# A change to a kernel

A Trainium2 kernel in raw Bass. Each change is traced through the code before it is run; then its result is given, and at the end why.

## The inputs

The reference program's inputs, by name, type and shape:

~~~text
L0_attn_a_x: float32 [2, 1024, 256]
L0_attn_a_wq: float32 [256, 256]
L0_attn_a_wk: float32 [256, 64]
L0_attn_a_wv: float32 [256, 64]
L0_attn_a_wo: float32 [256, 256]
L0_attn_b_Wq: float32 [256, 256]
L0_attn_b_bq: float32 [256]
L0_attn_b_Wk: float32 [256, 256]
L0_attn_b_bk: float32 [256]
L0_attn_b_Wv: float32 [256, 256]
L0_attn_b_bv: float32 [256]
L0_attn_b_Wo: float32 [256, 256]
L0_attn_b_bo: float32 [256]
L0_ffn_w_gate_up: float32 [2048, 256]
L0_ffn_w_down: float32 [256, 1024]
~~~

## The kernel

This version passes the check below. Parts that the changes do not touch are left out, as marked.

~~~python
from collections import namedtuple
from contextlib import ExitStack
import concourse.bass as bass
from concourse import mybir
F32 = mybir.dt.float32
F32R = mybir.dt.float32r
BF16 = mybir.dt.bfloat16
ALU = mybir.AluOpType
ACT = mybir.ActivationFunctionType
AX_X = mybir.AxisListType.X
ds = bass.ds
P = 128
BATCH, SEQ, DIM = 2, 1024, 256
TILES = BATCH * SEQ // P
KC = DIM // P
CHUNK = 4
CHUNKS = TILES // CHUNK
NT = CHUNK * P
# ... lines 19 to 23 left out
PARTS = 3
QB = SEQ // P
# ... lines 26 to 30 left out
MROW = 96
# ... lines 32 to 38 left out
    a.heads, a.kv, a.bias = heads, kv_heads, bias
# ... lines 40 to 43 left out
    a.nqk = (heads + kv_heads) * d
    a.nv = kv_heads * d
    a.row = PARTS * d
    a.blocks = -(-(heads + kv_heads) * a.row // P)
    a.batches = 1 if a.blocks <= 8 else 2
# ... lines 49 to 69 left out
UNITS = max_units()
# ... lines 71 to 79 left out
def wait(eng, sem, value):
    if not isinstance(value, int) or value > 0:
        eng.wait_ge(sem, value)
def past(eng, sem, count):
    eng.wait_ge(sem, count + 1)
def open_counts(eng, *counts):
    for sem in counts:
        eng.nop().then_inc(sem, 1)
def hybrid_layer(nc, x_in, wq_a, wk_a, wv_a, wo_a, wq_b, bq_b, wk_b, bk_b, wv_b, bv_b, wo_b, bo_b,
                 w_gate_up, w_down, rope, out):
    A = attention_shapes(32, 8, False)
    B = attention_shapes(16, 16, True)
# ... lines 92 to 96 left out
    with ExitStack() as ctx:
        def sb(name, shape, dt=F32):
            return ctx.enter_context(nc.sbuf_tensor(name, shape, dt))
# ... lines 100 to 102 left out
        PS = ctx.enter_context(nc.psum_tensor("PS", [P, 8, NT], F32))
        PSB = PS[:, :, :].bitcast(BF16)
# ... lines 105 to 115 left out
        w_gu = w_ffn[:, 0:2 * KC * INTER].rearrange("p (k n) -> p k n", k=KC)
        w_dn = w_ffn[:, 2 * KC * INTER:].rearrange("p (m n) -> p m n", m=MC)
        bias_qkv = sb("bias_qkv", [P, 3 * DIM])
        bias_out = sb("bias_out", [P, DIM])
        rope_sb = sb("rope_sb", [P, QB, 2 * A.d])
        ident = sb("ident", [P, P])
        ident_b = sb("ident_b", [P, P], BF16)
        mask_b = sb("mask_b", [P, P], BF16)
        v_st = sb("v_st", [P, QB, HG, 32])
        mx = sb("mx", [P, 2, QB, HG])
        neg_rest = sb("neg_rest", [P, QB, HG])
        neg_m = sb("neg_m", [P, PARTS, HG, QB], BF16)
        mT = sb("mT", [PARTS * HG * QB, P], BF16)
        o_sb = sb("o_sb", [P, NT])
        rden = sb("rden", [P, 4, HG, 1])
        raw_b = sb("raw_b", [P, 4, KC, DIM])
# ... lines 132 to 137 stand in the diff
            def att_sb(name, shape, dt=F32):
                return attention_ctx.enter_context(nc.sbuf_tensor(name, shape, dt))
            QT = att_sb("QT", [P, 3, HG * SEQ], BF16)
            KT = att_sb("KT", [P, 3, HG * SEQ], BF16)
            v_all = att_sb("v_all", [P, TILES, DIM])
            attn_mem = att_sb("attn_mem", [P, TILES * DIM])
            work = att_sb("work", [P, 3 * HG * NT])
        attn = attn_mem[:, :].rearrange("p (t n) -> p t n", t=TILES)
        parts_T = attn_mem[:, 0:B.blocks * NT // 2].bitcast(BF16).rearrange("p (b t) -> p b t", b=B.blocks)
        PT = work[:, :].rearrange("p (s h q) -> p s h q", s=3, h=HG)
        raw_gu = work[:, 0:16 * DIM].rearrange("p (o n) -> p o n", o=16)
        raw_dn = work[:, 16 * DIM:16 * DIM + 2 * INTER].rearrange("p (o n) -> p o n", o=2)
        w_split = [sb("w_high", [P, 3 * KC * INTER], F32R), sb("w_low", [P, 3 * KC * INTER], F32R)]
        xnT_split = [sb("xnT_high", [P, KC, NT], F32R), sb("xnT_low", [P, KC, NT], F32R)]
        h_split = [sb("h_high", [P, MC, NT], F32R), sb("h_low", [P, MC, NT], F32R)]
        gate_sb = sb("gate_sb", [P, 2, NT])
        h_sb = sb("h_sb", [P, 2, NT])
        w_gu_split = [w[:, 0:2 * KC * INTER].rearrange("p (k n) -> p k n", k=KC) for w in w_split]
        w_dn_split = [w[:, 2 * KC * INTER:3 * KC * INTER].rearrange("p (m n) -> p m n", m=MC) for w in w_split]
        WEIGHT_BANKS_OF = [[raw_gu[:, o + i, k * P:(k + 1) * P] for i in range(4)]
                           for k in range(KC) for o in range(0, 2 * INTER // P, 4)]
        WEIGHT_BANKS_TO = [w_gu[:, k, o * P:(o + 4) * P] for k in range(KC) for o in range(0, 2 * INTER // P, 4)]
        WEIGHT_BANKS_OF += [[raw_dn[:, o, (m + i) * P:(m + i + 1) * P] for i in range(2) for o in range(KC)]
                            for m in range(0, MC, 2)]
        WEIGHT_BANKS_TO += [w_dn[:, m:m + 2, :].rearrange("p m n -> p (m n)") for m in range(0, MC, 2)]
# ... lines 163 to 171 stand in the diff
        ATT = {L: sems(f"att_{L}", att_names) for L in "ab"}
        WO = {L: sems(f"wo_{L}", "split_high split_low at_ready t_ready atT_ready y_ready bias_added x_added") for L in "ab"}
        FFN = [sems(f"ffn{n}", "xn_ready xt_ready x_high x_low gu_ready silu_done h_ready h_high h_low y_ready x_added")
               for n in range(2)]
        s_out = sems("out", "stored")
        block = ctx.enter_context(nc.Block())
        @block.sync
        def _(sp):
            for c in range(CHUNKS):
                wait(sp, s_in.x, 16 * c)
                sp.dma_start(x[:, c * CHUNK:(c + 1) * CHUNK, :],
# ... lines 183 to 193 stand in the diff
                    wait(sp, s.st_ready, 2 * STEPS * (g - 2))
                    wait(sp, s.loaded, 16 * L.loads * g)
                    q_src = scratch[ds(j * (HG * L.row), HG * L.row), ds(seq * SEQ, SEQ)]
                    q_src = q_src.rearrange("(h r) t -> r h t", h=HG)
                    k_src = scratch[ds(j * (L.kh * L.row) + L.heads * L.row, L.kh * L.row), ds(seq * SEQ, SEQ)]
                    k_src = k_src.rearrange("(h r) t -> r h t", h=L.kh)
                    for part, n, row in L.q_runs:
                        dst = QT[row:row + n * L.d, ds(g % 3, 1), :].rearrange("p x (h t) -> p (x h) t", h=HG)
                        sp.dma_start(dst, q_src[part * L.d:(part + n) * L.d, :, :]).then_inc(s.loaded, 16)
                    for part, n, row in L.k_runs:
                        for r in range(n):
                            dst = KT[row + r * L.d:row + (r + 1) * L.d, ds(g % 3, 1), 0:L.kh * SEQ]
                            sp.dma_start(dst.rearrange("p x (h t) -> p (x h) t", h=L.kh),
                                         k_src[part * L.d:(part + 1) * L.d, :, :]).then_inc(s.loaded, 16)
                def load_max(g):
                    sp.wait_ge(s.mT_copied, g + 1)
                    sp.dma_start(scratch_m, mT[:, :]).then_inc(s.m_stored, 16)
                    sp.wait_ge(s.m_stored, g * 16 + 16)
                    sp.dma_start(QT[MROW:MROW + PARTS, ds(g % 3, 1), :].rearrange("p x n -> p (x n)"),
                                 scratch_m.rearrange("(r x) t -> r (x t)", r=PARTS)).then_inc(s.m_loaded, 16)
                def group(g, second=True):
# ... lines 215 to 221 stand in the diff
                load(0)
                load(1)
                load_max(0)
                group(0)
                with sp.Fori(1, L.groups - 2) as g:
                    group(g)
# ... lines 228 to 232 left out
            with sp.Fori(0, CHUNKS) as c:
                past(sp, FFN[1].x_added, c * CHUNK + CHUNK)
                sp.dma_start(out_rows[:, ds(c * CHUNK, CHUNK), :], x[:, ds(c * CHUNK, CHUNK), :])\
                    .then_inc(s_out.stored, 16)
            sp.wait_ge(s_out.stored, 16 * CHUNKS)
        @block.gpsimd
        def _(pool):
            nc.gpsimd.memset(ident[:, :], 1.0).then_inc(s_in.zero, 1)
# ... lines 241 to 247 left out
            nc.gpsimd.tensor_copy(ident_b[:, :], ident[:, :]).then_inc(s_in.const, 1)
# ... lines 249 to 252 left out
            nc.gpsimd.memset(KT[MROW:MROW + PARTS, :, :], 1.0).then_inc(s_in.ones, 1)
# ... lines 254 to 271 left out
            nc.gpsimd.memset(KT[MROW:MROW + PARTS, :, :], 1.0).then_inc(s_in.padded_again, 1)
            attention(B, ATT["b"])
        @block.scalar
        def _(act):
            for dst, src in ((w_qkv_a[:, :, 0:A.nq], wq_a), (w_qkv_a[:, :, A.nq:A.nqk], wk_a),
                             (w_qkv_a[:, :, A.nqk:A.nqk + A.nv], wv_a)):
                act.dma_start(dst, src.rearrange("(k p) n -> p k n", p=P)).then_inc(s_in.wa, 16)
            act.dma_start(rope_sb[:, :, :], rope.rearrange("(t p) n -> p t n", p=P)).then_inc(s_in.rope, 16)
            act.dma_start(raw_gu, w_gate_up.rearrange("(o p) n -> p o n", p=P)).then_inc(s_in.wgu, 16)
            act.dma_start(raw_dn, w_down.rearrange("(o p) n -> p o n", p=P)).then_inc(s_in.wgu, 16)
            for n, w in enumerate((wq_b, wk_b, wv_b, wo_b)):
                act.dma_start(raw_b[:, n, :, :], w.rearrange("(o p) n -> p o n", p=P)).then_inc(s_in.wb, 16)
            for n, b in enumerate((bq_b, bk_b, bv_b)):
                act.dma_start(bias_qkv[:, n * DIM:(n + 1) * DIM], b.partition_broadcast(P)).then_inc(s_in.bias, 16)
            act.dma_start(bias_out[:, :], bo_b.partition_broadcast(P)).then_inc(s_in.bias, 16)
            def spread_of(ln):
                act.wait_ge(ln.aggregated, TILES)
# ... lines 289 to 320 stand in the diff
                    src = PS[:, n % 4, :]
                    if len(dst.shape) == 3:
                        src = src.rearrange("p (k c) -> p k c", k=KC)
                    nc.scalar.activation(dst, src, ACT.Copy).then_inc(s_in.raw_copied, 1)
            def attention(L, s):
                def copy_o(g, c):
                    wait(act, s.pv_done, STEPS * g + (4, STEPS)[c])
                    wait(act, s.ot_ready, 2 * g + c)
                    nc.scalar.activation(o_sb[:, :], PS[:, 6, :], ACT.Copy).then_inc(s.o_copied, 1)
                def copy_mT(g):
                    wait(act, s.mT_ready, g + 1)
                    wait(act, s.m_loaded, 16 * g)
                    nc.scalar.activation(mT[:, :], PSB[0:PARTS * HG * QB, 7, 0:P], ACT.Copy).then_inc(s.mT_copied, 1)
                def group(g, first=False, last=False):
                    for step, (c, j) in enumerate(CHUNK_STEP):
                        off = max(0, j - 4 * c) * P
                        wait(act, s.pv_done, STEPS * g + step - 2)
                        for half in range(2):
                            wait(act, s.st_ready, 2 * STEPS * g + 2 * step + half + 1)
# ... lines 340 to 354 left out
            def out_projection(s, att, L):
                act.wait_ge(att.normed, 2 * L.groups)
                with act.Fori(0, CHUNKS) as c:
                    past(act, s.t_ready, c * CHUNK)
                    for u in range(CHUNK):
                        nc.scalar.activation(xn[:, u, :], attn[:, ds(c * CHUNK + u, 1), :].rearrange("p x n -> p (x n)"),
                                             ACT.Copy).then_inc(s.at_ready, 1)
# ... lines 362 to 364 left out
            def feed_forward(f):
# ... lines 366 to 373 left out
                def chunk(c, last=False):
                    for m in range(MC):
                        act.wait_ge(f.gu_ready, MC * c + m + 1)
                        past(act, f.h_ready, MC * c + max(0, m - 1))
                        nc.scalar.activation(gate_sb[:, m % 2, :], PS[:, 2 + 2 * (m % 2), :],
                                             ACT.Silu).then_inc(f.silu_done, 1)
                        if m > 0:
                            h_high(c, m - 1)
                    h_high(c, MC - 1)
                    if not last:
                        x_high(c + 1)
# ... lines 385 to 402 left out
        def _(dve):
            nc.vector.memset(eps[:, :], EPS).then_inc(s_in.const, 1)
            nc.vector.memset(parts[:, :, :], 0.0).then_inc(s_in.const, 1)
            for t in range(TILES):
# ... lines 407 to 409 left out
            def norm_factors(ln):
                dve.wait_ge(ln.stats, TILES)
                for t in range(TILES):
                    nc.vector.bn_aggr(mean_var[:, t, :], stats[:, t, :]).then_inc(ln.aggregated, 1)
                dve.wait_ge(ln.spread, 1)
                nc.vector.reciprocal(rstd[:, :], spread[:, :]).then_inc(ln.ready, 1)
                dve.wait_ge(ln.ready, 1)
            def x_tile(t):
                return x[:, ds(t, 1), :].rearrange("p x n -> p (x n)")
            def normed(dst, t):
# ... lines 420 to 487 stand in the diff
                    for n in UNIT_RUNS[run]:
                        i, which, heads, k0, w = UNITS[n]
                        wait(dve, s.s_ready, len(UNITS) * g + n + 1)
                        nc.vector.tensor_reduce(mx[:, which, i, heads[0]:heads[0] + len(heads)],
                                                PS[:, 4 + n % 2, 0:len(heads) * w].rearrange("p (h k) -> p h k", k=w),
                                                axis=AX_X, op=ALU.max).then_inc(s.s_reduced, 1)
                def negate_max(g):
                    wait(dve, s.s_reduced, len(UNITS) * (g + 1))
# ... lines 496 to 498 left out
                    rest = neg_rest[:, :, :].rearrange("p i h -> p h i")
                    wait(dve, s.neg_step, 4 * g + 1)
                    wait(dve, s.mT_ready, g)
                    nc.vector.tensor_scalar(neg_m[:, 0, :, :], m, -1.0, None, ALU.mult).then_inc(s.neg_step, 1)
                    wait(dve, s.neg_step, 4 * g + 2)
                    nc.vector.scalar_tensor_tensor(out=rest, in0=m, scalar=-1.0, in1=neg_m[:, 0, :, :],
                                                   op0=ALU.mult, op1=ALU.subtract).then_inc(s.neg_step, 1)
                    wait(dve, s.neg_step, 4 * g + 3)
                    nc.vector.tensor_copy(neg_m[:, 1, :, :], rest).then_inc(s.neg_step, 1)
                    wait(dve, s.neg_step, 4 * g + 4)
                    nc.vector.tensor_tensor(neg_m[:, 2, :, :], rest, neg_m[:, 1, :, :],
                                            ALU.subtract).then_inc(s.neg_ready, 1)
                def stage_v(g):
                    wait(dve, s.pv_done, STEPS * g)
                    src = v_all[:, ds((g // L.per_seq) * QB, QB), ds((g % L.per_seq) * (L.kh * D), L.kh * D)]
                    nc.vector.tensor_copy(v_st[:, :, 0:L.kh, 0:D],
                                          src.rearrange("p t (h d) -> p t h d", d=D)).then_inc(s.v_staged, 1)
                def normalise(g, c):
                    wait(dve, s.ot_ready, 2 * g + c + 1)
                    o = PS[:, 7, :].rearrange("p (t h r) -> p t h r", t=4, h=HG)
                    wait(dve, s.normed, 2 * g + c)
                    nc.vector.reciprocal(rden[:, :, :, :], o[:, :, :, D:D + 1]).then_inc(s.rden_ready, 1)
                    wait(dve, s.rden_ready, 2 * g + c + 1)
                    dst = attn[:, ds((g // L.per_seq) * QB + 4 * c, 4), ds((g % L.per_seq) * (HG * D), HG * D)]
                    nc.vector.tensor_tensor(dst.rearrange("p t (h d) -> p t h d", d=D), o[:, :, :, 0:D],
                                            rden[:, :, :, :].broadcast_to([P, 4, HG, D]),
                                            ALU.mult).then_inc(s.normed, 1)
                def group(g, first=False, one_ahead=True, two_ahead=True):
                    for step in range(STEPS):
# ... lines 528 to 531 left out
                            reduce_units(g + 2, step + LEAD - STEPS)
                        if step == BEHIND - 1:
                            stage_v(g)
                        if step == 3 and not first:
                            normalise(g - 1, 1)
                        if step == STEPS - LEAD - 1 and one_ahead:
                            negate_max(g + 1)
# ... lines 539 to 545 stand in the diff
                    reduce_units(0, run)
                negate_max(0)
                for run in range(LEAD):
                    reduce_units(1, run)
                group(0, first=True)
                with dve.Fori(1, L.groups - 2) as g:
# ... lines 552 to 555 left out
            def out_projection(s, ln, bias):
                open_counts(dve, s.x_added)
                with dve.Fori(0, CHUNKS) as c:
                    t0 = c * CHUNK
                    past(dve, s.y_ready, t0)
                    for u in range(CHUNK):
# ... lines 562 to 565 left out
                        if bias:
                            nc.vector.tensor_tensor(x_tile(t0 + u), x_tile(t0 + u), bias_out[:, :],
                                                    ALU.add).then_inc(s.bias_added, 1)
                    for i in range(SPLITS):
                        dve.wait_ge(s.split_high, c * SPLITS + i + 1)
                        piece = ds(c * (SPLITS * NT) + i * NT, NT)
                        nc.vector.tensor_tensor(w_split[1][:, piece], w_ffn[:, piece], w_split[0][:, piece].bitcast(F32),
                                                ALU.subtract).then_inc(s.split_low, 1)
                    for u in range(CHUNK):
                        past(dve, s.y_ready, t0 + u + 1)
                        if bias:
                            dve.wait_ge(s.bias_added, t0 + u + 1)
                        nc.vector.tensor_tensor(x_tile(t0 + u), x_tile(t0 + u), PS[:, 4 + u, 0:DIM],
                                                ALU.add).then_inc(s.x_added, 1)
                    for u in range(CHUNK):
                        past(dve, s.x_added, t0 + u + 1)
                        nc.vector.bn_stats(stats[:, ds(t0 + u, 1), :].rearrange("p x n -> p (x n)"),
                                           x_tile(t0 + u)).then_inc(ln.stats, 1)
            def feed_forward(f, ln):
                open_counts(dve, f.h_ready, f.h_low, f.x_low, f.x_added)
                def norm(c, u):
                    wait(dve, f.xt_ready, KC * c)
                    normed(xn[:, u, :], c * CHUNK + u).then_inc(f.xn_ready, 1)
# ... lines 589 to 597 left out
                def chunk(c, last=False):
                    for m in range(MC):
                        dve.wait_ge(f.silu_done, MC * c + m + 1)
                        past(dve, f.h_low, MC * c + max(0, m - 1))
                        nc.vector.tensor_tensor(h_sb[:, m % 2, :], gate_sb[:, m % 2, :], PS[:, 3 + 2 * (m % 2), :],
                                                ALU.mult).then_inc(f.h_ready, 1)
                        if m > 0:
                            h_low(c, m - 1)
                        if 0 < m <= CHUNK and not last:
                            norm(c + 1, m - 1)
                    h_low(c, MC - 1)
                    if not last:
                        x_low(c + 1)
                    for u in range(CHUNK):
                        t = c * CHUNK + u
                        past(dve, f.y_ready, t + 1)
                        nc.vector.tensor_tensor(x_tile(t), x_tile(t), PS[:, 6 + u % 2, 0:DIM],
                                                ALU.add).then_inc(f.x_added, 1)
                        if ln is not None:
                            past(dve, f.x_added, t + 1)
                            nc.vector.bn_stats(stats[:, ds(t, 1), :].rearrange("p x n -> p (x n)"),
                                               x_tile(t)).then_inc(ln.stats, 1)
# ... lines 620 to 633 left out
            dve.wait_ge(s_in.bias, 64)
            qkv(B, QKV["b"])
            attention(B, ATT["b"], QKV["b"])
            out_projection(WO["b"], LN[3], True)
            norm_factors(LN[3])
            feed_forward(FFN[1], None)
        @block.tensor
        def _(pe):
            pe.wait_ge(s_in.const, 4)
# ... lines 643 to 687 stand in the diff
                for n, blocks in enumerate(WEIGHT_BANKS_OF):
                    wait(pe, s_in.raw_copied, n - 3)
                    for i, src in enumerate(blocks):
                        last = nc.tensor.transpose(PS[:, n % 4, i * P:(i + 1) * P], src, ident[:, :])
                    last.then_inc(s_in.raw_T, 1)
            def attention(L, s, q):
                def QTg(g):
                    return QT[:, ds(g % 3, 1), :].rearrange("p x n -> p (x n)")
                def KTg(g):
                    return KT[:, ds(g % 3, 1), :].rearrange("p x n -> p (x n)")
                def k_head(h):
                    return h if L.kh > 1 else 0
                def scores(g, units):
                    qt, kt = QTg(g), KTg(g)
                    for n in units:
                        if n == 0:
                            wait(pe, s.loaded, 16 * L.loads * (g + 1))
                        i, which, heads, k0, w = UNITS[n]
                        wait(pe, s.s_reduced, len(UNITS) * g + n - 1)
                        for x0, h in enumerate(heads):
# ... lines 708 to 710 left out
                            last = nc.tensor.matmul(dst, qt[0:MROW, h * SEQ + i * P:h * SEQ + (i + 1) * P],
                                                    kt[0:MROW, kcol:kcol + w], start=True, stop=not diagonal)
                            if diagonal:
                                last = nc.tensor.matmul(dst[:, w - P:w], ident_b[:, :], mask_b[:, :],
                                                        start=False, stop=True)
                        last.then_inc(s.s_ready, 1)
                def scores_T(g, step, half):
# ... lines 718 to 720 left out
                    if step == 0 and half == 0:
                        wait(pe, s.m_loaded, 16 * (g + 1))
                    wait(pe, s.exp_done, 2 * STEPS * g + 2 * step + half - 1)
                    for h in (2 * half, 2 * half + 1):
                        kcol, qcol = k_head(h) * SEQ + j * P, h * SEQ + c * NT
                        last = nc.tensor.matmul(PS[:, h, off:NT], kt[:, kcol:kcol + P], qt[:, qcol + off:qcol + NT],
                                                start=True, stop=True)
                    last.then_inc(s.st_ready, 1)
                def weigh(g, step):
# ... lines 730 to 737 left out
                    else:
                        wait(pe, s.exp_done, 2 * STEPS * g + 2 * step + 2)
                    for h in range(HG):
                        last = nc.tensor.matmul(PS[32 * h:32 * (h + 1), 6, off:NT], v_st[:, j, k_head(h), :],
                                                PT[:, step % 3, h, off:NT], start=(j == 0), stop=(j == 4 * c + 3))
                    last.then_inc(s.pv_done, 1)
                def transpose_o(g, c):
                    wait(pe, s.o_copied, 2 * g + c + 1)
                    if c == 0:
                        wait(pe, s.normed, 2 * g)
                    elif isinstance(g, int) and g == L.groups - 1:
                        wait(pe, s.normed, 2 * g + 1)
                    else:
                        wait(pe, s.mT_copied, g + 2)
                    for i in range(4):
                        last = nc.tensor.transpose(PS[:, 7, i * P:(i + 1) * P], o_sb[:, i * P:(i + 1) * P], ident[:, :])
                    last.then_inc(s.ot_ready, 1)
                def transpose_max(g):
                    wait(pe, s.neg_ready, g + 1)
                    wait(pe, s.normed, 2 * g - 1)
                    nc.tensor.transpose(PSB[0:PARTS * HG * QB, 7, 0:P], neg_m[:, :, :, :].rearrange("p r h i -> p (r h i)"),
                                        ident_b[:, :]).then_inc(s.mT_ready, 1)
                def group(g, first=False, one_ahead=True, two_ahead=True):
                    for step in range(STEPS):
# ... lines 762 to 771 left out
                        elif not first:
                            weigh(g - 1, step - BEHIND + STEPS)
                        scores(ahead, units[2:])
                        if step == 2 and not first:
                            transpose_o(g - 1, 1)
                        if step == 6:
# ... lines 778 to 784 stand in the diff
                transpose_max(0)
                for run in range(LEAD):
                    scores(1, UNIT_RUNS[run])
                group(0, first=True)
                with pe.Fori(1, L.groups - 2) as g:
                    group(g)
# ... lines 791 to 795 left out
            def out_projection(s, w):
                open_counts(pe, s.t_ready, s.y_ready)
                with pe.Fori(0, CHUNKS) as c:
                    t0 = c * CHUNK
                    for u in range(CHUNK):
                        pe.wait_ge(s.at_ready, t0 + u + 1)
                        nc.tensor.transpose(PS[:, u, 0:P], xn[:, u, 0:P], ident[:, :])
                        nc.tensor.transpose(PS[:, u, P:DIM], xn[:, u, P:DIM], ident[:, :]).then_inc(s.t_ready, 1)
                    past(pe, s.x_added, t0)
                    for u in range(CHUNK):
                        pe.wait_ge(s.atT_ready, t0 + u + 1)
                        for k in range(KC):
                            last = nc.tensor.matmul(PS[:, 4 + u, 0:DIM], xnT[:, k, u * P:(u + 1) * P], w[:, k, :],
                                                    start=(k == 0), stop=(k == KC - 1))
                        last.then_inc(s.y_ready, 1)
            def feed_forward(f, wo):
# ... lines 812 to 816 left out
                def transpose_x(c):
                    past(pe, f.x_low, KC * c)
                    for k in range(KC):
                        for u in range(CHUNK):
                            if k == 0:
                                pe.wait_ge(f.xn_ready, CHUNK * c + u + 1)
                            last = nc.tensor.transpose(PS[:, k, u * P:(u + 1) * P], xn[:, u, k * P:(k + 1) * P],
                                                       ident[:, :])
                        last.then_inc(f.xt_ready, 1)
                def gate_up(c):
                    for m in range(MC):
                        past(pe, f.h_ready, MC * c + max(0, m - 1))
                        for half in range(2):
                            col = half * INTER + m * P
                            for k in range(KC):
                                if m == 0 and half == 0:
                                    past(pe, f.x_low, KC * c + k + 1)
                                last = split_products([w[:, k, col:col + P] for w in w_gu_split],
# ... lines 835 to 837 left out
                def down(c):
                    for u in range(CHUNK):
                        past(pe, f.x_added, CHUNK * c + max(0, u - 1))
                        for m in range(MC):
                            if u == 0:
                                past(pe, f.h_low, MC * c + m + 1)
                            last = split_products([h[:, m, u * P:(u + 1) * P] for h in h_split],
# ... lines 845 to 867 left out
def _rope_table(seq, d, theta=10000.0):
# ... lines 869 to 871 left out
    cos, sin = np.cos(phase), np.sin(phase)
# ... lines 873 to 886 left out
~~~

## The check

Each version is built for the chip and then run in the instruction-level simulator with its race detector on. The run must end, and the outputs must be finite and agree with the reference within bounds. A version can fail by a data race, a semaphore race, a deadlock, NaN or inf, wrong values, a read of memory that it has not written, or a refusal by the build. The simulator fills memory that was never written with NaN and refuses most reads of bytes that still belong to an earlier tile.

## Change 1, to the kernel above

~~~diff
--- before.py
+++ after.py
@@ -132,6 +132,7 @@
         xn = sb("xn", [P, CHUNK, DIM])
         xnT = sb("xnT", [P, KC, NT])
         qk = sb("qk", [P, 2, 2 * DIM])
+        qk_rest = sb("qk_rest", [P, 2, 2 * DIM])
         qk_rot = sb("qk_rot", [P, A.nqk])
         parts = sb("parts", [P, 2, B.blocks * P], BF16)
         with ExitStack() as attention_ctx:
@@ -163,9 +164,14 @@
         WEIGHT_BANKS_OF += [[raw_b[:, n, o, k * P:(k + 1) * P] for k in range(KC) for o in range(KC)]
                             for n in range(4)]
         WEIGHT_BANKS_TO += [w_qkv_b[:, :, n * DIM:(n + 1) * DIM] for n in range(3)] + [w_out_b[:, :, :]]
+        def by_head(L, buffer, u):
+            return buffer[:, u % 2, 0:L.nqk].rearrange("p (h d) -> p h d", d=L.d)
+        def part(L, u):
+            return parts[:, u % 2, 0:(L.heads + L.kv) * L.row].rearrange("p (h r d) -> p h r d", r=PARTS, d=L.d)
         s_in = sems("start", "x wa rope wb wgu bias zero const pad ones padded_again raw_T raw_copied")
         LN = [sems(f"ln{n}", "stats aggregated spread ready") for n in range(4)]
-        qkv_names = "xn_ready xt_ready xnT_ready qkv_ready qk_read v_read rotated own parts_ready pt_ready pt_copied stored"
+        qkv_names = ("xn_ready xt_ready xnT_ready qkv_ready qk_read v_read own rotated part0 rest part1 parts_ready "
+                     "pt_ready pt_copied stored_even stored_odd")
         att_names = ("loaded m_stored m_loaded s_ready s_reduced st_ready exp_done masked pv_done v_staged o_copied "
                      "ot_ready rden_ready normed neg_step neg_ready mT_ready mT_copied")
         QKV = {L: sems(f"qkv_{L}", qkv_names) for L in "ab"}
@@ -183,11 +189,13 @@
                              x_rows[:, c * CHUNK:(c + 1) * CHUNK, :]).then_inc(s_in.x, 16)
             sp.dma_start(w_out_a[:, :, :], wo_a.rearrange("(k p) n -> p k n", p=P)).then_inc(s_in.wa, 16)
             def store_parts(L, q, scratch):
-                open_counts(sp, q.stored)
+                open_counts(sp, q.stored_even, q.stored_odd)
                 rows = scratch.rearrange("(b p) t -> p b t", p=P)
                 with sp.Fori(0, CHUNKS) as c:
-                    past(sp, q.pt_copied, c * (CHUNK * L.batches) + CHUNK * L.batches)
-                    sp.dma_start(rows[:, :, ds(c * NT, NT)], parts_T[:, 0:L.blocks, :]).then_inc(q.stored, 16)
+                    for half, stored in enumerate((q.stored_even, q.stored_odd)):
+                        past(sp, q.pt_copied, (c * CHUNK + (half + 1) * CHUNK // 2) * L.batches)
+                        sp.dma_start(rows[:, :, ds(c * NT + half * NT // 2, NT // 2)],
+                                     parts_T[:, 0:L.blocks, half * NT // 2:(half + 1) * NT // 2]).then_inc(stored, 16)
             def attention(L, s, q, scratch):
                 def load(g):
                     seq, j = g // L.per_seq, g % L.per_seq
@@ -215,7 +223,8 @@
                     if second:
                         load(g + 2)
                     load_max(g + 1)
-                past(sp, q.stored, 16 * CHUNKS)
+                past(sp, q.stored_even, 16 * CHUNKS)
+                past(sp, q.stored_odd, 16 * CHUNKS)
                 sp.wait_ge(s_in.ones, 2)
                 if L is B:
                     sp.wait_ge(s_in.padded_again, 3)
@@ -289,32 +298,45 @@
                 nc.scalar.activation(spread[:, :], mean_var[:, :, 1], ACT.Sqrt, bias=eps[:, 0:1]).then_inc(ln.spread, 1)
             def qkv(L, q):
                 open_counts(act, q.xnT_ready, q.pt_copied)
-                with act.Fori(0, CHUNKS) as c:
-                    t0 = c * CHUNK
-                    def copy_xT(u):
-                        past(act, q.xt_ready, t0 + u + 1)
-                        past(act, q.qkv_ready, t0)
-                        nc.scalar.activation(xnT[:, :, u * P:(u + 1) * P],
-                                             PS[:, u % 2, 0:DIM].rearrange("p (k t) -> p k t", k=KC),
-                                             ACT.Copy).then_inc(q.xnT_ready, 1)
-                    def copy_parts(u):
-                        n = L.blocks // L.batches
-                        for k in range(L.batches):
-                            past(act, q.pt_ready, t0 * L.batches + u * L.batches + k + 1)
-                            if u == 0 and k == 0:
-                                past(act, q.stored, c * 16)
-                            bank = 6 + (u * L.batches + k) % 2
-                            nc.scalar.activation(parts_T[:, k * n:(k + 1) * n, u * P:(u + 1) * P],
-                                                 PSB[:, bank, 0:n * P].rearrange("p (b t) -> p b t", b=n),
-                                                 ACT.Copy).then_inc(q.pt_copied, 1)
-                    copy_xT(0)
-                    copy_xT(1)
-                    for u in range(CHUNK):
-                        if u + 2 < CHUNK:
-                            copy_xT(u + 2)
-                        if u > 0:
-                            copy_parts(u - 1)
-                    copy_parts(CHUNK - 1)
+                def copy_xT(t0, u):
+                    past(act, q.xt_ready, t0 + u + 1)
+                    slot = u % CHUNK
+                    nc.scalar.activation(xnT[:, :, slot * P:(slot + 1) * P],
+                                         PS[:, u % 2, 0:DIM].rearrange("p (k t) -> p k t", k=KC),
+                                         ACT.Copy).then_inc(q.xnT_ready, 1)
+                def part0(t0, u):
+                    past(act, q.rotated, t0 + u + 1)
+                    past(act, q.pt_ready, (t0 + max(0, u - 1)) * L.batches)
+                    nc.scalar.activation(part(L, u)[:, :, 0, :], by_head(L, qk, u), ACT.Copy).then_inc(q.part0, 1)
+                def part1(t0, u):
+                    act.wait_ge(q.rest, t0 + u + 1)
+                    nc.scalar.activation(part(L, u)[:, :, 1, :], by_head(L, qk_rest, u), ACT.Copy).then_inc(q.part1, 1)
+                def copy_parts(t0, u):
+                    n = L.blocks // L.batches
+                    for k in range(L.batches):
+                        past(act, q.pt_ready, (t0 + u) * L.batches + k + 1)
+                        if u % 2 == 0 and k == 0:
+                            past(act, (q.stored_even, q.stored_odd)[u // 2], t0 // CHUNK * 16)
+                        bank = 6 + (u * L.batches + k) % 2
+                        nc.scalar.activation(parts_T[:, k * n:(k + 1) * n, u * P:(u + 1) * P],
+                                             PSB[:, bank, 0:n * P].rearrange("p (b t) -> p b t", b=n),
+                                             ACT.Copy).then_inc(q.pt_copied, 1)
+                def chunk(t0, last=False):
+                    for u in range(CHUNK):
+                        if not last or u + 1 < CHUNK:
+                            part0(t0, u + 1)
+                        if not last:
+                            copy_xT(t0, u + 4)
+                        if not last or u + 1 < CHUNK:
+                            part1(t0, u + 1)
+                        copy_parts(t0, u)
+                for u in range(4):
+                    copy_xT(0, u)
+                part0(0, 0)
+                part1(0, 0)
+                with act.Fori(0, CHUNKS - 1) as c:
+                    chunk(c * CHUNK)
+                chunk((CHUNKS - 1) * CHUNK, last=True)
             def transposed_weights():
                 for n, dst in enumerate(WEIGHT_BANKS_TO):
                     act.wait_ge(s_in.raw_T, n + 1)
@@ -420,68 +442,68 @@
                 return nc.vector.tensor_scalar(dst, x_tile(t), mean_var[:, ds(t, 1), 0], rstd[:, ds(t, 1)],
                                                ALU.subtract, ALU.mult)
             def qkv(L, q):
-                open_counts(dve, q.qk_read, q.v_read, q.parts_ready)
-                own = 3 if L.bias else 6
+                open_counts(dve, q.qk_read, q.v_read, q.rotated, q.parts_ready)
                 H = L.heads + L.kv
-                with dve.Fori(0, CHUNKS) as c:
-                    t0 = c * CHUNK
-                    def norm(u):
-                        past(dve, q.xt_ready, t0 + max(0, u - 1))
-                        normed(xn[:, u % 2, :], t0 + u).then_inc(q.xn_ready, 1)
-                    def project(u):
-                        t = t0 + u
-                        base = t * own
-                        src = PS[:, 2 + 2 * (u % 2), 0:L.nqk]
-                        r, rest = qk[:, 0, 0:L.nqk], qk[:, 1, 0:L.nqk]
-                        past(dve, q.qkv_ready, t + 1)
-                        if L.bias:
-                            nc.vector.tensor_tensor(r, src, bias_qkv[:, 0:L.nqk], ALU.add).then_inc(q.qk_read, 1)
-                            nc.vector.tensor_tensor(v_all[:, ds(t, 1), :].rearrange("p x n -> p (x n)"),
-                                                    PS[:, 3 + 2 * (u % 2), 0:L.nv], bias_qkv[:, L.nqk:L.nqk + L.nv],
-                                                    ALU.add).then_inc(q.v_read, 1)
-                            past(dve, q.qk_read, t + 1)
-                            k = 0
-                        else:
-                            nc.vector.tensor_copy(v_all[:, ds(t, 1), 0:L.nv].rearrange("p x n -> p (x n)"),
-                                                  PS[:, 2 + 2 * (u % 2), L.nqk:L.nqk + L.nv]).then_inc(q.v_read, 1)
-                            cos = rope_sb[:, ds(t % QB, 1), 0:L.d].broadcast_to([P, H, L.d])
-                            nc.vector.tensor_tensor(r.rearrange("p (h d) -> p h d", d=L.d),
-                                                    src.rearrange("p (h d) -> p h d", d=L.d), cos,
-                                                    ALU.mult).then_inc(q.own, 1)
-                            pairs = "p (h d e) -> p h d e"
-                            rot = qk_rot[:, :].rearrange(pairs, h=H, e=2)
-                            raw = src.rearrange(pairs, h=H, e=2)
-                            sin = rope_sb[:, ds(t % QB, 1), L.d:2 * L.d].rearrange("p x (d e) -> p x d e", e=2)
-                            nc.vector.tensor_tensor(rot[:, :, :, 0], raw[:, :, :, 1],
-                                                    sin[:, :, :, 0].broadcast_to([P, H, L.d // 2]),
-                                                    ALU.mult).then_inc(q.own, 1)
-                            nc.vector.tensor_tensor(rot[:, :, :, 1], raw[:, :, :, 0],
-                                                    sin[:, :, :, 1].broadcast_to([P, H, L.d // 2]),
-                                                    ALU.mult).then_inc(q.qk_read, 1)
-                            dve.wait_ge(q.own, base + 2)
-                            past(dve, q.qk_read, t + 1)
-                            nc.vector.tensor_tensor(r, r, qk_rot[:, :], ALU.add).then_inc(q.own, 1)
-                            dve.wait_ge(q.own, base + 3)
-                            k = 3
-                        part = parts[:, u % 2, 0:H * L.row].rearrange("p (h r d) -> p h r d", r=PARTS, d=L.d)
-                        r3 = r.rearrange("p (h d) -> p h d", d=L.d)
-                        rest3 = rest.rearrange("p (h d) -> p h d", d=L.d)
-                        past(dve, q.pt_ready, (t0 + max(0, u - 1)) * L.batches)
-                        nc.vector.tensor_copy(part[:, :, 0, :], r3).then_inc(q.own, 1)
-                        dve.wait_ge(q.own, base + k + 1)
-                        past(dve, q.parts_ready, t)
-                        nc.vector.tensor_tensor(rest3, r3, part[:, :, 0, :], ALU.subtract).then_inc(q.own, 1)
-                        dve.wait_ge(q.own, base + k + 2)
-                        nc.vector.tensor_copy(part[:, :, 1, :], rest3).then_inc(q.own, 1)
-                        dve.wait_ge(q.own, base + k + 3)
-                        nc.vector.tensor_tensor(part[:, :, 2, :], rest3, part[:, :, 1, :],
-                                                ALU.subtract).then_inc(q.parts_ready, 1)
-                    norm(0)
-                    norm(1)
-                    for u in range(CHUNK):
-                        if u + 2 < CHUNK:
-                            norm(u + 2)
-                        project(u)
+                def norm(t0, u):
+                    past(dve, q.xt_ready, t0 + max(0, u - CHUNK + 1))
+                    normed(xn[:, u % CHUNK, :], t0 + u).then_inc(q.xn_ready, 1)
+                def project(t0, u):
+                    t = t0 + u
+                    src = PS[:, 2 + 2 * (u % 2), 0:L.nqk]
+                    r = qk[:, u % 2, 0:L.nqk]
+                    past(dve, q.qkv_ready, t + 1)
+                    past(dve, q.parts_ready, t0 + max(0, u - 1))
+                    if L.bias:
+                        nc.vector.tensor_tensor(r, src, bias_qkv[:, 0:L.nqk], ALU.add).then_inc(q.rotated, 1)
+                        nc.vector.tensor_tensor(v_all[:, ds(t, 1), :].rearrange("p x n -> p (x n)"),
+                                                PS[:, 3 + 2 * (u % 2), 0:L.nv], bias_qkv[:, L.nqk:L.nqk + L.nv],
+                                                ALU.add).then_inc(q.v_read, 1)
+                        return
+                    cos = rope_sb[:, ds(t % QB, 1), 0:L.d].broadcast_to([P, H, L.d])
+                    nc.vector.tensor_tensor(r.rearrange("p (h d) -> p h d", d=L.d),
+                                            src.rearrange("p (h d) -> p h d", d=L.d), cos,
+                                            ALU.mult).then_inc(q.own, 1)
+                    past(dve, q.rotated, t)
+                    pairs = "p (h d e) -> p h d e"
+                    rot = qk_rot[:, :].rearrange(pairs, h=H, e=2)
+                    raw = src.rearrange(pairs, h=H, e=2)
+                    sin = rope_sb[:, ds(t % QB, 1), L.d:2 * L.d].rearrange("p x (d e) -> p x d e", e=2)
+                    nc.vector.tensor_tensor(rot[:, :, :, 0], raw[:, :, :, 1],
+                                            sin[:, :, :, 0].broadcast_to([P, H, L.d // 2]),
+                                            ALU.mult).then_inc(q.own, 1)
+                    nc.vector.tensor_tensor(rot[:, :, :, 1], raw[:, :, :, 0],
+                                            sin[:, :, :, 1].broadcast_to([P, H, L.d // 2]),
+                                            ALU.mult).then_inc(q.qk_read, 1)
+                    nc.vector.tensor_copy(v_all[:, ds(t, 1), 0:L.nv].rearrange("p x n -> p (x n)"),
+                                          PS[:, 2 + 2 * (u % 2), L.nqk:L.nqk + L.nv]).then_inc(q.v_read, 1)
+                    dve.wait_ge(q.own, t * 2 + 2)
+                    past(dve, q.qk_read, t + 1)
+                    nc.vector.tensor_tensor(r, r, qk_rot[:, :], ALU.add).then_inc(q.rotated, 1)
+                def rest(t0, u):
+                    dve.wait_ge(q.part0, t0 + u + 1)
+                    nc.vector.tensor_tensor(by_head(L, qk_rest, u), by_head(L, qk, u), part(L, u)[:, :, 0, :],
+                                            ALU.subtract).then_inc(q.rest, 1)
+                def part2(t0, u):
+                    dve.wait_ge(q.part1, t0 + u + 1)
+                    nc.vector.tensor_tensor(part(L, u)[:, :, 2, :], by_head(L, qk_rest, u), part(L, u)[:, :, 1, :],
+                                            ALU.subtract).then_inc(q.parts_ready, 1)
+                def chunk(t0, last=False):
+                    for u in range(CHUNK):
+                        more = not last or u + 1 < CHUNK
+                        if more:
+                            project(t0, u + 1)
+                        part2(t0, u)
+                        if not last:
+                            norm(t0, u + 4)
+                        if more:
+                            rest(t0, u + 1)
+                for u in range(CHUNK):
+                    norm(0, u)
+                project(0, 0)
+                rest(0, 0)
+                with dve.Fori(0, CHUNKS - 1) as c:
+                    chunk(c * CHUNK)
+                chunk((CHUNKS - 1) * CHUNK, last=True)
             def attention(L, s, q):
                 D = L.d
                 def reduce_units(g, run):
@@ -539,7 +561,8 @@
                         if step == 7:
                             normalise(g, 0)
                 past(dve, q.v_read, TILES)
-                past(dve, q.stored, 16 * CHUNKS)
+                past(dve, q.stored_even, 16 * CHUNKS)
+                past(dve, q.stored_odd, 16 * CHUNKS)
                 if L is B:
                     nc.vector.memset(v_st[:, :, :, D:D + 1], 1.0).then_inc(s_in.ones, 1)
                 for run in range(STEPS):
@@ -643,45 +666,50 @@
             pe.wait_ge(s_in.wa, 16 * 4)
             def qkv(L, q, w):
                 open_counts(pe, q.xt_ready, q.qkv_ready, q.pt_ready)
-                with pe.Fori(0, CHUNKS) as c:
-                    t0 = c * CHUNK
-                    def transpose_x(u):
-                        pe.wait_ge(q.xn_ready, t0 + u + 1)
-                        past(pe, q.xnT_ready, t0 + max(0, u - 1))
-                        nc.tensor.transpose(PS[:, u % 2, 0:P], xn[:, u % 2, 0:P], ident[:, :])
-                        nc.tensor.transpose(PS[:, u % 2, P:DIM], xn[:, u % 2, P:DIM], ident[:, :])\
-                            .then_inc(q.xt_ready, 1)
-                    def project(u):
-                        past(pe, q.xnT_ready, t0 + u + 1)
-                        past(pe, q.qk_read, t0 + max(0, u - 1))
-                        past(pe, q.v_read, t0 + max(0, u - 1))
-                        pieces = [(0, 0, L.nqk + L.nv)] if L.nqk + L.nv <= NT else [(0, 0, L.nqk), (1, L.nqk, L.nv)]
-                        for bank, n0, n in pieces:
-                            for k in range(KC):
-                                last = nc.tensor.matmul(PS[:, 2 + 2 * (u % 2) + bank, 0:n],
-                                                        xnT[:, k, u * P:(u + 1) * P], w[:, k, n0:n0 + n],
-                                                        start=(k == 0), stop=(k == KC - 1))
-                        last.then_inc(q.qkv_ready, 1)
-                    def transpose_parts(u):
-                        n = L.blocks // L.batches
-                        past(pe, q.parts_ready, t0 + u + 1)
-                        for k in range(L.batches):
-                            b = u * L.batches + k
-                            past(pe, q.pt_copied, t0 * L.batches + max(0, b - 1))
-                            for i in range(n):
-                                last = nc.tensor.transpose(PSB[:, 6 + b % 2, i * P:(i + 1) * P],
-                                                           parts[:, u % 2, (k * n + i) * P:(k * n + i + 1) * P],
-                                                           ident_b[:, :])
-                            last.then_inc(q.pt_ready, 1)
-                    transpose_x(0)
-                    transpose_x(1)
-                    for u in range(CHUNK):
-                        if u + 2 < CHUNK:
-                            transpose_x(u + 2)
-                        project(u)
-                        if u > 0:
-                            transpose_parts(u - 1)
-                    transpose_parts(CHUNK - 1)
+                def transpose_x(t0, u):
+                    pe.wait_ge(q.xn_ready, t0 + u + 1)
+                    past(pe, q.xnT_ready, t0 + max(0, u - 1))
+                    for k in range(KC):
+                        last = nc.tensor.transpose(PS[:, u % 2, k * P:(k + 1) * P],
+                                                   xn[:, u % CHUNK, k * P:(k + 1) * P], ident[:, :])
+                    last.then_inc(q.xt_ready, 1)
+                def project(t0, u):
+                    past(pe, q.xnT_ready, t0 + u + 1)
+                    past(pe, q.rotated if L.bias else q.qk_read, t0 + max(0, u - 1))
+                    past(pe, q.v_read, t0 + max(0, u - 1))
+                    pieces = [(0, 0, L.nqk), (1, L.nqk, L.nv)] if L.bias else [(0, 0, L.nqk + L.nv)]
+                    slot = u % CHUNK
+                    for bank, n0, n in pieces:
+                        for k in range(KC):
+                            last = nc.tensor.matmul(PS[:, 2 + 2 * (u % 2) + bank, 0:n],
+                                                    xnT[:, k, slot * P:(slot + 1) * P], w[:, k, n0:n0 + n],
+                                                    start=(k == 0), stop=(k == KC - 1))
+                    last.then_inc(q.qkv_ready, 1)
+                def transpose_parts(t0, u):
+                    n = L.blocks // L.batches
+                    past(pe, q.parts_ready, t0 + u + 1)
+                    for k in range(L.batches):
+                        b = u * L.batches + k
+                        past(pe, q.pt_copied, t0 * L.batches + max(0, b - 1))
+                        for i in range(n):
+                            last = nc.tensor.transpose(PSB[:, 6 + b % 2, i * P:(i + 1) * P],
+                                                       parts[:, u % 2, (k * n + i) * P:(k * n + i + 1) * P],
+                                                       ident_b[:, :])
+                        last.then_inc(q.pt_ready, 1)
+                def chunk(t0, last=False):
+                    for u in range(CHUNK):
+                        if not last:
+                            transpose_x(t0, u + 4)
+                        if not last or u + 2 < CHUNK:
+                            project(t0, u + 2)
+                        transpose_parts(t0, u)
+                for u in range(2):
+                    transpose_x(0, 2 * u)
+                    transpose_x(0, 2 * u + 1)
+                    project(0, u)
+                with pe.Fori(0, CHUNKS - 1) as c:
+                    chunk(c * CHUNK)
+                chunk((CHUNKS - 1) * CHUNK, last=True)
             def transpose_weights():
                 pe.wait_ge(s_in.wgu, 32)
                 pe.wait_ge(s_in.wb, 64)
@@ -778,7 +806,7 @@
                             transpose_o(g, 0)
                         if step == MT_STEP and one_ahead:
                             transpose_max(g + 1)
-                past(pe, q.qk_read, TILES)
+                past(pe, q.rotated if L.bias else q.qk_read, TILES)
                 past(pe, q.v_read, TILES)
                 past(pe, q.pt_copied, TILES * L.batches)
                 scores(0, range(len(UNITS)))
~~~

### Trace

1. Hunks in order.
   - Adds `qk_rest` [P,2,512] F32.
   - Adds `by_head` and `part` helpers. Splits `stored` into `stored_even` and `stored_odd`. Adds semaphores `part0 rest part1`.
   - SP stores `parts_T` in two halves per chunk, then waits on both counts before attention.
   - ACT `qkv` is pipelined across chunks and takes over the copies into parts 0 and 1. The `qkv_ready` wait in `copy_xT` is gone.
   - DVE `qkv` is pipelined: `xn` uses 4 slots, `qk` 2 slots, and `own` counts 2 per tile.
   - PE `qkv` is pipelined: banks 0/1 for x, 2..5 for projections, 6/7 for parts. Layer B waits on `rotated` in place of `qk_read`.

2. Sizes. CHUNKS=4 and TILES=16. A has d=8, nqk=320, nv=64, 8 blocks, 1 batch. B has d=16, nqk=512, nv=256, 12 blocks, 2 batches. Does `qk_rest` (4096 bytes) fit? The attention part is 24576+24576+16384+16384+24576 = 106496. The printed and inferable rest is x 16384, FFN weights 24576, projection weights about 13312, five 4096 buffers, `raw_b` 8192, `parts` 6144 and small ones, near 99700. The sum is about 206200, against about 208 KiB. Some declarations are left out, so this is an estimate, with over 6 KiB free. Semaphores: 16·2+13+16+36+16+22+1 = 136 of the 256 on the core, of which some are reserved.

3. xnT reuse. `copy_xT(t0, u + 4)` overwrites slot u and waits only on `past(act, q.xt_ready, t0 + u + 5)`. Can project(t0+u) still be reading that slot? PE order is T0 T1 P0 T2 T3 P1, then T(u+4), P(u+2), parts(u). P0 and P1 precede T4, and P2 precedes T6. The Trainium skill's TensorE page says MATMULs start and complete in program order, so the `xt_ready` increment of T(t+4) comes after P(t) has read. The removed wait is replaced.

4. x banks 0/1. T(t) waits `xnT_ready` for t-1 tiles: T2 needs 1, T3 needs 2, T4 needs 3 (t0=0, u=4, `max(0,3)`). T15 (t0=8, u=7) needs 14. The previous user of the bank is tile t-2, copied in each case.

5. xn. `norm(t0,u+4)` waits `xt_ready` ≥ t0+u+1 tiles, so tile t-4, which held the slot, has been transposed. In layer B, norms 0..3 wait for nothing of B. The FFN0 transposes that read all four slots were finished before DVE passed the last `f.y_ready`.

6. Projection banks. P(t0,u+2) waits for `qk_read` or `rotated`, and `v_read`, of t0+u+1 tiles, which is t-1. Bank 2 at tile 2 needs tile 0 read: count 1. In A the cos multiply has no wait of PE on `own`. It precedes the `qk_read` instruction on the DVE queue, which the skill's PSUM page calls strict FIFO. Moreover, `v_read` and `qk_read` follow it, and the add of the same tile waits on `own`. In B `rotated` is the add that reads banks 2/4, and `v_read` covers 3/5.

7. qk and qk_rot. project(t) waits `parts_ready` ≥ t-1 tiles. At t=2 that is 1: part2(0) finished, hence part1(0), rest(0) and part0(0). Slot t%2 of both `qk` and `qk_rest` is free. `qk_rot` has one copy: `past(dve, q.rotated, t)` stands before its first write, so the add of t-1 is complete. Same-engine reads: `own` ≥ 2t+2 and `qk_read` ≥ t+1 before the add. At t=0: 2; at t=15: 32, the total. These counts have no spare increments.

8. Cross-engine chain for one tile. rotated → ACT part0 → DVE rest → ACT part1 → DVE part2 → `parts_ready` → PE. `part0` and `rest` and `part1` are not opened, and their waits are plain `wait_ge(..., t+1)`. `rotated` is opened by DVE and is read with `past`. Consistent.

9. parts slots. part0(t) waits `pt_ready` ≥ (t-1)·batches; at t=2 in B it is 2, both batches of tile 0. Can ACT race the DVE zero memset of `parts`? PE waits `s_in.const` ≥ 4 before qkv, and ACT's first write depends on PE → DVE → `rotated`. The 64 pad columns in A (960 to 1023) keep the memset zeros.

10. parts_T halves. SP waits for (4c+2) and (4c+4) tiles times batches, then moves columns 0:256 and 256:512. ACT before u=0 waits `stored_even` ≥ 16c+1, and before u=2 `stored_odd` ≥ 16c+1. At c=3 that is 49 = 1+3·16. Does one semaphore have two DMAs in flight? The next even store needs `pt_copied` of chunk c+1, which needs the full previous even count, so no. `t0 // CHUNK * 16` has the same form as the index arithmetic on `g` elsewhere. Attention waits for 65 on each before `attn` is written over `parts_T`.

11. Banks 6/7. PE waits `pt_copied` ≥ b-1 over the chunk base. For B, tile 4, k=0: 8, with b=0 after base 8; all earlier ones copied.

12. Deadlock, by hand. Prologue: norms 0..3; T0 T1; ACT copies 0,1; P0; T2 T3; copies 2,3; P1. DVE project(0), rest(0); ACT part0(0), part1(0). u=0: DVE project(1), part2(0), norm(4); ACT part0(1) needs `rotated` 1's tile, present. PE T4 after norm(4), P2, parts(0). ACT copy 4. DVE rest(1) needs part0(1), already issued before copy 4. ACT part1(1), copy_parts(0). u=1: project(2) needs P2, part0(2) needs parts(0): both issued earlier. A middle trip (t0=4) has the same shape. Last chunk t0=12: P14, P15, no T; parts 12..15; DVE part2(15) last. Every issued count totals 16.

13. Handover and operands. PE then waits `qk_read` or `rotated`, `v_read` and `pt_copied` totals. ACT operands are SBUF or PSUM reads with SBUF writes, which is legal. `v_all` in B overlies FFN buffers, whose PE readers ended before DVE left FFN0. Whether a left-out line still names `q.stored` is not visible.

14. Forecast: nothing found fails. The riskiest new access is ACT's `copy_xT(t0, u + 4)` into an `xnT` slot without the old wait; `past(act, q.xt_ready, t0 + u + 1)` closes it through PE order. The remaining risk is the space estimate and unprinted lines.

Verdict before the run: it passes the check (chance of passing: 88 in 100).

### Result

The version passed the check.

## Why change 1 passed

A near version deadlocked:

~~~text
DeadlockException: Deadlock detected!
simulate(): machine quiescent with 7 timeline(s) still parked — deadlock:
  Core 0: DVE waits for PE, PE waits for DVE.
  The program has branches, so an instruction said to be still to come may never run.
  Core 0: DVE is stuck at I-3364 (EventSemaphore, just before kernel.py:457): qkv_b_qkv_ready (Sem148) is 1 and must be >= 2. PE I-7045 (Matmult, kernel.py:684) would add 1, but comes 4 instructions after I-7041, where PE is stuck; 7 more instructions would add to it.
[cut]
~~~

From that version to this one:

~~~diff
--- before.py
+++ after.py
@@ -306,5 +306,5 @@
                                          ACT.Copy).then_inc(q.xnT_ready, 1)
                 def part0(t0, u):
-                    act.wait_ge(q.rotated, t0 + u + 1)
+                    past(act, q.rotated, t0 + u + 1)
                     past(act, q.pt_ready, (t0 + max(0, u - 1)) * L.batches)
                     nc.scalar.activation(part(L, u)[:, :, 0, :], by_head(L, qk, u), ACT.Copy).then_inc(q.part0, 1)
@@ -443,5 +443,5 @@
                                                ALU.subtract, ALU.mult)
             def qkv(L, q):
-                open_counts(dve, q.qk_read, q.v_read, q.parts_ready)
+                open_counts(dve, q.qk_read, q.v_read, q.rotated, q.parts_ready)
                 H = L.heads + L.kv
                 def norm(t0, u):
@@ -464,5 +464,5 @@
                                             src.rearrange("p (h d) -> p h d", d=L.d), cos,
                                             ALU.mult).then_inc(q.own, 1)
-                    wait(dve, q.rotated, t)
+                    past(dve, q.rotated, t)
                     pairs = "p (h d e) -> p h d e"
                     rot = qk_rot[:, :].rearrange(pairs, h=H, e=2)
~~~

The easiest place to break is the first projection of layer B. There PE waits `past(pe, q.rotated if L.bias else q.qk_read, t0 + max(0, u - 1))`. With t0 = 0 and u = 0 the argument is 0, and `past` asks for value 1. No tile can supply that 1, because the first `rotated` of B comes from DVE's `project(0, 0)`, which first waits for `qkv_ready` 2. The line that supplies it is `open_counts(dve, q.qk_read, q.v_read, q.rotated, q.parts_ready)`.

The near version opened every count there except `rotated`. Its message shows `qkv_b_qkv_ready` at 1, PE's opening alone, with 2 needed, and PE parked at I-7041. The message does not name PE's semaphore, but it says that PE waits for DVE; of the two DVE counts that PE's `project` waits on in B, `rotated` and `v_read`, only `rotated` was unopened, so it stood at 0. B issues two pieces of `KC` = 2 matmuls, four in all, which fits I-7045 coming 4 after I-7041 if the `v_read` wait between them has no instruction of its own. Layer A passed because its PE waits on `qk_read`, which was opened.

The two edits to `past`, in ACT's `part0` and before DVE's `qk_rot` writes, shift the readers by the same one. The rule comes from the code: `past` waits for `count + 1`. `xnT` reuse holds through PE's in-order matmuls, as the skill's TensorE page states.

On a chip. No chip run of this version is shown, and a pass in the simulator leaves that open.

The trace in hindsight. The forecast was right. Step 8 came nearest ("`rotated` is opened by DVE and is read with `past`"), but it did not take PE's first wait in B, and step 12's hand run left that wait out.

Step 5, "norms 0..3 wait for nothing of B": each waits for B's `xt_ready` ≥ 1, PE's opening. Step 9, "at t=2 in B it is 2": `past` waits for 3, the opening plus two batches. Steps 7 and 11 drop the same one: the wait on `qk_read` before the add is for t+2, of which one is the opening, and the wait on `pt_copied` at tile 4 of B is for 9, not 8. Step 12, "Every issued count totals 16": `own` gains 32 in A, and `pt_ready` and `pt_copied` gain 32 each in B, without openings.

Step 2's space sum and step 13's remarks on `v_all` and `q.stored` rested on left-out lines. The pass settles that space sufficed and that no unseen line broke the build.

To carry over. When a wait written as `past` moves to another semaphore, check that the semaphore is in an `open_counts` and that every reader allows for the extra one; then work the zero-count wait of each layer by hand, since only the opening can meet it.
